# A change to a kernel

A Trainium2 kernel in Tile for eight cores. Each change is traced through the code before it is run; then its result is given, and at the end why.

## The inputs

From the reference program:

~~~python
kernel_name = 'mk_sandwich_d1_jaxref_r8_66b27e'
_drawn_inputs = setup_float32
def setup_float32(seed: int=0):
    np.random.seed(seed)
    _w = jnp.asarray
    def _L0_attn_setup():
        import jax, jax.numpy as jnp
        import numpy as np
        H = 16
        HD = 64
        W = 128
        G = 32
        EPS = 1e-06
        NEG = -1e+30
        key = jax.random.key(0)
        ks = jax.random.split(key, 7)
        B, S, D = (1, 1024, 128)
        inner = H * HD
        s = 0.02
        return {'x': jax.random.normal(ks[0], (B, S, D), jnp.float32), 'norm_w': jnp.ones((D,), jnp.float32), 'w_q': jax.random.normal(ks[1], (D, inner), jnp.float32) * s, 'w_k': jax.random.normal(ks[2], (D, inner), jnp.float32) * s, 'w_v': jax.random.normal(ks[3], (D, inner), jnp.float32) * s, 'w_out': jax.random.normal(ks[4], (inner, D), jnp.float32) * s, 'scorer_w': jax.random.normal(ks[5], (D, 1), jnp.float32) * s, 'scorer_b': jnp.zeros((1,), jnp.float32)}
    _L0_attn_in = _L0_attn_setup()
    def _L0_ffn_setup():
        import jax, jax.numpy as jnp
        import numpy as np
        NUM_EXPERTS = 8
        CAPACITY = 80
        key = jax.random.key(0)
        ks = jax.random.split(key, 5)
        D, E, F = (128, NUM_EXPERTS, 512)
        inputs = jax.random.normal(ks[0], (2, 256, D), dtype=jnp.float32)
        gate_w = jax.random.normal(ks[1], (D, E), dtype=jnp.float32) * 0.02
        gate_b = jnp.zeros((E,), dtype=jnp.float32)
        w1 = jax.random.normal(ks[2], (E, D, F), dtype=jnp.float32) * 0.02
        b1 = jnp.zeros((E, F), dtype=jnp.float32)
        w2 = jax.random.normal(ks[3], (E, F, D), dtype=jnp.float32) * 0.02
        b2 = jnp.zeros((E, D), dtype=jnp.float32)
        return {'inputs': inputs, 'gate_w': gate_w, 'gate_b': gate_b, 'w1': w1, 'b1': b1, 'w2': w2, 'b2': b2}
    _L0_ffn_in = _L0_ffn_setup()
    _d = {'L0_attn_x': _L0_attn_in['x'], 'L0_attn_norm_w': _L0_attn_in['norm_w'], 'L0_attn_w_q': _L0_attn_in['w_q'], 'L0_attn_w_k': _L0_attn_in['w_k'], 'L0_attn_w_v': _L0_attn_in['w_v'], 'L0_attn_w_out': _L0_attn_in['w_out'], 'L0_attn_scorer_w': _L0_attn_in['scorer_w'], 'L0_attn_scorer_b': _L0_attn_in['scorer_b'], 'L0_ffn_gate_w': _L0_ffn_in['gate_w'], 'L0_ffn_gate_b': _L0_ffn_in['gate_b'], 'L0_ffn_w1': _L0_ffn_in['w1'], 'L0_ffn_b1': _L0_ffn_in['b1'], 'L0_ffn_w2': _L0_ffn_in['w2'], 'L0_ffn_b2': _L0_ffn_in['b2']}
    _x0 = _d['L0_attn_x']
    _d['L0_attn_x'] = jax.random.normal(jax.random.fold_in(jax.random.key(0), 1), (1, 2048, 128), dtype=_x0.dtype)
    del _x0
    return _d
def setup_float32(seed=0):
    import zlib
    import numpy as np
    out = dict(_drawn_inputs(seed))
    spreads = {'L0_attn_norm_w': (1.0, 0.2),
     'L0_ffn_gate_b': (0.0, 0.1),
     'L0_ffn_b1': (0.0, 0.1),
     'L0_ffn_b2': (0.0, 0.1)}
    factors = {'L0_attn_w_q': 3.087, 'L0_attn_w_k': 3.775}
    for name, (base, spread) in spreads.items():
        noise = np.random.default_rng([zlib.crc32(name.encode()), seed]).standard_normal(out[name].shape)
        drawn = base * np.exp(spread * noise) if base else spread * noise
        out[name] = jnp.asarray(drawn.astype(out[name].dtype))
    for name, factor in factors.items():
        out[name] = (out[name] * factor).astype(out[name].dtype)
    return out
def setup_inputs():
    return {k: jnp.asarray(v).astype(jnp.bfloat16) for k, v in setup_float32(0).items()}
~~~

## The kernel

This version passes the check below.

~~~python
import concourse.bass as bass
from concourse import mybir
F32 = mybir.dt.float32
F16 = mybir.dt.float16
BF = mybir.dt.bfloat16
I32 = mybir.dt.int32
ALU = mybir.AluOpType
ACTF = mybir.ActivationFunctionType
AX = mybir.AxisListType
GROUPS = [list(range(8))]
NEG = -1.0e30
TINY = 1.1754943508222875e-38
def input_shard_spec():
    return {"L0_attn_x": (None, ("core_a", "core_b", "hbm"), None)}
def kernel(tc, ins, outs):
    nc = tc.nc
    v, s, g, pe, sp = nc.vector, nc.scalar, nc.gpsimd, nc.tensor, nc.sync
    x = ins["L0_attn_x"][0]
    out = outs[0]
    with tc.sbuf_pool(name="sb", bufs=1) as sb, \
         tc.psum_pool(name="pa", bufs=3) as pa, \
         tc.psum_pool(name="pb", bufs=2) as pb, \
         tc.manual_schedule(engines={mybir.EngineType.PE, mybir.EngineType.Activation, mybir.EngineType.DVE}):
        def T(shape, dt, name):
            return sb.tile(shape, dt, name=name)
        def PA(shape, dt=F32):
            return pa.tile(shape, dt, name="A", tag="A")
        def PB(shape, dt=F32):
            return pb.tile(shape, dt, name="B", tag="B")
        def mm(o_, l_, r_, start, stop=True):
            return pe.matmul(o_, lhsT=l_, rhs=r_, start=start, stop=stop, skip_group_check=True)
        xp = T([128, 2, 128], BF, "xp")
        sp.dma_start(out=xp[:], in_=x.rearrange("(p t) d -> p t d", t=2))
        nwc = T([128, 1], BF, "nwc")
        nwr = T([128, 128], BF, "nwr")
        swr = T([128, 128], BF, "swr")
        s.dma_start(out=nwr[:], in_=ins["L0_attn_norm_w"][:].unsqueeze(0).to_broadcast([128, 128]))
        sp.dma_start(out=swr[:], in_=ins["L0_attn_scorer_w"][:, :].rearrange("d o -> o d").to_broadcast([128, 128]))
        s.dma_start(out=nwc[:], in_=ins["L0_attn_norm_w"][:].unsqueeze(1))
        s.preload_act_table_set("natural_log_exp_and_others")
        gw = T([128, 8], BF, "gw")
        sp.dma_start(out=gw[:], in_=ins["L0_ffn_gate_w"][:, :])
        wk = T([128, 1024], BF, "wk")
        wq = T([128, 1024], BF, "wq")
        wv = T([128, 1024], BF, "wv")
        sp.dma_start(out=wk[:], in_=ins["L0_attn_w_k"][:, :])
        s.dma_start(out=wq[:], in_=ins["L0_attn_w_q"][:, :])
        sp.dma_start(out=wv[:], in_=ins["L0_attn_w_v"][:, :])
        gbr = T([128, 8], BF, "gbr")
        wob = T([128, 8, 128], BF, "wob")
        sp.dma_start(out=wob[:], in_=ins["L0_attn_w_out"][:, :].rearrange("(c p) d -> p c d", p=128))
        sp.dma_start(out=gbr[:], in_=ins["L0_ffn_gate_b"][:].unsqueeze(0).to_broadcast([128, 8]))
        b1 = T([128, 512], BF, "b1")
        b2 = T([80, 8, 128], BF, "b2")
        w1 = T([128, 8, 512], BF, "w1")
        w2 = T([128, 8, 4, 128], BF, "w2")
        eps5 = T([128, 1], F32, "eps5")
        g.memset(eps5[:], 1e-5)
        eps11 = T([128, 1], F32, "eps11")
        g.memset(eps11[:], 1e-11)
        warm_r = T([128, 512], F16, "warm_r")
        v.memset(warm_r[:], 0.0)
        one32 = T([128, 128], F32, "one32")
        v.memset(one32[:], 1.0)
        negt = T([128, 256], F32, "negt")
        v.memset(negt[:], -TINY)
        oneh = T([128, 128], F16, "oneh")
        v.memset(oneh[:], 1.0)
        oneb = T([128, 128], BF, "oneb")
        g.memset(oneb[:], 1.0)
        cand = T([16, 2, 66], F32, "cand")
        v.memset(cand[:], 0.0)
        kgbd = T([128, 8, 64], F16, "kgbd")
        v.memset(kgbd[:], 0.0)
        vg = T([128, 4, 65], F16, "vg")
        id32 = T([128, 128], F32, "id32")
        g.affine_select(out=id32[:], in_=one32[:], compare_op=ALU.is_equal, fill=0.0, base=0,
                        pattern=[[1, 128]], channel_multiplier=-1)
        idb = T([128, 128], BF, "idb")
        g.tensor_copy(out=idb[:], in_=id32[:])
        idh = T([128, 128], F16, "idh")
        g.tensor_copy(out=idh[:], in_=id32[:])
        tie = T([128, 2, 256], F32, "tie")
        for t in range(2):
            g.affine_select(out=tie[:, t], in_=negt[:], compare_op=ALU.is_gt, fill=0.0, base=t,
                            pattern=[[-1, 2], [-2, 128]], channel_multiplier=2)
        bias2 = T([128, 1], F32, "bias2")
        g.memset(bias2[:], 2.0)
        def iota32(shape, pattern, base, cm, name, dt=F32):
            t = T(shape, I32, name + "_i")
            g.iota(t[:], pattern=pattern, base=base, channel_multiplier=cm)
            f = T(shape, dt, name)
            g.tensor_copy(out=f[:], in_=t[:])
            return f
        z16 = T([128, 2, 129], F16, "z16")
        li_ = T([128, 2], I32, "li_")
        g.iota(li_[:], pattern=[[1, 2]], base=0, channel_multiplier=2)
        g.tensor_copy(out=z16[:, :, 128], in_=li_[:])
        slot4 = iota32([128, 4, 32], [[0, 4], [1, 32]], 0, 0, "slot4")
        pid_i = T([1, 1], I32, "pid_i")
        wp = PA([128, 512])
        for _ in range(8):
            mm(wp[:], warm_r[:, 0:128], warm_r[:], True)
        def rsqrt(dst, src, scale, bias, name):
            ln = T([128, 2], F32, name)
            s.activation(out=ln[:], in_=src, func=ACTF.Ln, scale=scale, bias=bias)
            s.activation(out=dst, in_=ln[:], func=ACTF.Exp, scale=-0.5)
            return ln
        def stats(src, name):
            st = T([128, 2, 6], F32, name + "_st")
            mv = T([128, 2, 2], F32, name + "_mv")
            for t in range(2):
                v.bn_stats(out=st[:, t], in_=src[:, t])
            for t in range(2):
                v.bn_aggr(out=mv[:, t], in_=st[:, t])
            return mv
        xTp = PA([128, 256], BF)
        for t in range(2):
            pe.transpose(xTp[:, t * 128:(t + 1) * 128], in_=xp[:, t], identity=idb[:])
        mvx = stats(xp, "xp")
        rz = T([128, 2], F32, "rz")
        rsqrt(rz[:], mvx[:, :, 1], 1.0 + 1e-6, eps11[:, 0:1], "lnz")
        rx = T([128, 2], F32, "rx")
        rsqrt(rx[:], mvx[:, :, 1], 1.0, eps5[:, 0:1], "lnrx")
        ws = T([128, 128], F32, "ws")
        v.tensor_tensor(out=ws[:], in0=nwr[:], in1=swr[:], op=ALU.mult)
        nmr = T([128, 2], F32, "nmr")
        jk = [T([128, 256], F32, "jk0"), T([128, 256], F32, "jk1")]
        dot = T([128, 2], F32, "dot")
        for t in range(2):
            v.scalar_tensor_tensor(out=jk[t][:, 0:128], in0=xp[:, t], scalar=mvx[:, t, 0:1], in1=ws[:], op0=ALU.subtract,
                                   op1=ALU.mult, accum_out=dot[:, t:t + 1])
            if t == 0:
                v.scalar_tensor_tensor(out=nmr[:], in0=mvx[:, :, 0], scalar=-1.0, in1=rz[:], op0=ALU.mult, op1=ALU.mult)
        sc = T([128, 2], F32, "sc")
        v.tensor_tensor(out=sc[:], in0=dot[:], in1=rz[:], op=ALU.mult)
        for t in range(2):
            s.activation(out=z16[:, t, 0:128], in_=xp[:, t], func=ACTF.Identity, scale=rz[:, t:t + 1], bias=nmr[:, t:t + 1])
        nw32 = T([128, 1], F32, "nw32")
        v.tensor_copy(out=nw32[:], in_=nwc[:])
        rp1 = PB([128, 256])
        for t in range(2):
            pe.transpose(rp1[:, t * 128:(t + 1) * 128], in_=sc[:, t:t + 1].to_broadcast([128, 128]), identity=id32[:])
        hTp = PB([128, 256], F16)
        for t in range(2):
            pe.transpose(hTp[:, t * 128:(t + 1) * 128], in_=z16[:, t, 0:128], identity=idh[:])
        hT = T([128, 256], F16, "hT")
        gw32 = T([128, 8], F32, "gw32")
        g.tensor_copy(out=gw32[:], in_=gw[:])
        s.activation(out=hT[:].rearrange("d (p t) -> d t p", t=2), in_=hTp[:].rearrange("d (t p) -> d t p", t=2),
                     func=ACTF.Copy, scale=nw32[:, 0:1])
        xT = T([128, 256], BF, "xT")
        s.copy(out=xT[:], in_=xTp[:])
        def ranks(rp, col, name):
            rk = T([128, 2], F32, name)
            for b in range(2):
                rk_i = v.scalar_tensor_tensor(out=jk[b][:].rearrange("p (t q) -> p t q", t=2), in0=rp, scalar=col(b),
                                              in1=tie[:, b].rearrange("p (t q) -> p t q", t=2), op0=ALU.subtract,
                                              op1=ALU.is_gt, accum_out=rk[:, b:b + 1])
            ranks.last = rk_i
            return rk
        pid = g.partition_id()
        g.store(pid_i[0:1, 0:1], pid)
        for _ in range(2):
            mm(wp[:], warm_r[:, 0:128], warm_r[:], True)
        rk1 = ranks(rp1[:].rearrange("p (t q) -> p t q", t=2), lambda b: sc[:, b:b + 1], "rk1")
        oh1 = T([128, 2, 32], F16, "oh1")
        v.tensor_tensor(out=oh1[:], in0=slot4[:, 0].unsqueeze(1).to_broadcast([128, 2, 32]), in1=rk1[:].unsqueeze(2).to_broadcast([128, 2, 32]), op=ALU.is_equal)
        oh1s = T([128, 2, 32], F32, "oh1s")
        v.tensor_tensor(out=oh1s[:], in0=slot4[:, 0].unsqueeze(1).to_broadcast([128, 2, 32]), in1=rk1[:].unsqueeze(2).to_broadcast([128, 2, 32]), op=ALU.is_equal)
        kT = T([128, 8, 256], F16, "kT")
        qT = T([128, 8, 256], F16, "qT")
        va = T([128, 2, 16, 65], F16, "va")
        g.memset(va[:, :, :, 64:65], 1.0)
        zero32 = T([128, 128], F32, "zero32")
        g.memset(zero32[:], 0.0)
        cmask = T([128, 128], BF, "cmask")
        g.affine_select(out=cmask[:], in_=zero32[:], compare_op=ALU.is_ge, fill=NEG,
                        base=0, pattern=[[1, 128]], channel_multiplier=-1)
        cm4 = cmask[:].unsqueeze(1).to_broadcast([128, 4, 128])
        PT = T([128, 2, 2, 2, 512], F16, "PT")
        def project(wt, dst, c4, *evac):
            p = PA([128, 4, 256])
            for c in range(4):
                cc_ = c4 * 4 + c
                mm(p[:, c], wt[:, cc_ * 128:(cc_ + 1) * 128], hT[:], c % 2 == 0)
            n_ = 4 // len(evac)
            es_ = [f(out=dst[:, c4 * 4 + n_ * i:c4 * 4 + n_ * i + n_], in_=p[:, n_ * i:n_ * i + n_]) for i, f in enumerate(evac)]
            if len(es_) == 2:
                tc.declare_no_dep(es_[1].ins, es_[0].ins, reason="separate banks")
        sps = {}
        def score_mm(hf, w):
            p = PA([128, 2, 512])
            sps[hf, w] = p
            for par in range(2):
                mm(p[:, par].rearrange("p (c q) -> p c q", c=4), idb[:], cm4, True, False)
            for c in range(4):
                cc_ = hf * 4 + c
                for par in range(2):
                    sl = slice(64 * par, 64 * par + 64)
                    mm(p[:, par, c * 128:(c + 1) * 128], kT[sl, cc_, w * 128:(w + 1) * 128],
                       qT[sl, cc_, w * 128:(w + 1) * 128], False)
        def score_exp(hf, w):
            s.activation(out=PT[:, w, hf], in_=sps[hf, w][:], func=ACTF.Exp, scale=0.125, bias=bias2[:, 0:1])
        vps = {}
        def value_mm(w):
            p = PA([128, 1024])
            vps[w] = p
            for c in range(2):
                mm(p[:, c * 512:(c + 1) * 512], hT[:, w * 128:(w + 1) * 128], wv[:, c * 512:(c + 1) * 512], True)
        def value_evac(w, c0, c1, evac):
            evac(out=va[:, w, c0:c1, 0:64], in_=vps[w][:].rearrange("p (h d) -> p h d", h=16)[:, c0:c1])
        project(wk, kT, 0, s.copy)
        project(wq, qT, 0, v.tensor_copy, s.copy)
        cpt = PB([128, 512])
        cp = cpt[0:16, 0:260].rearrange("p (b f) -> p b f", b=2)
        n = 0
        for b in range(2):
            for t in range(2):
                mm(cp[:, b, 0:129], oh1[:, t].rearrange("p (s b) -> p b s", b=2)[:, b], z16[:, t], n == 0, t == 1)
                n += 1
        for b in range(2):
            for t in range(2):
                mm(cp[:, b, 129:130], oh1s[:, t].rearrange("p (s b) -> p b s", b=2)[:, b], sc[:, t:t + 1], False, t == 1)
        for t in range(2):
            mm(cpt[:, 320:352], sc[:, t:t + 1].to_broadcast([128, 128]), oh1s[:, t], False, t == 1)
        gpp = PB([128, 3, 8])
        mm(gpp[:, 2], oneb[:], gw[:], True)
        for t in range(2):
            mm(gpp[:, t], xT[:, t * 128:(t + 1) * 128], gw[:], False)
        v.tensor_copy(out=cand[:].bitcast(F16)[:, :, 0:129], in_=cp[:, :, 0:129])
        v.tensor_copy(out=cand[:, :, 65:66], in_=cp[:, :, 129:130])
        candr = T([128, 32], F32, "candr")
        v.tensor_copy(out=candr[:], in_=cpt[:, 320:352])
        evs = T([128, 2, 66], F32, "evs")
        evr = T([128, 8, 32], F32, "evr")
        with tc.collective(replica_groups=GROUPS, shared_outs=[evs[:], evr[:]], sems=1) as cc:
            (recv,) = cc.sems
            inc = cc.remote_dma_broadcast_einops(evs[:].rearrange("p a b -> p (a b)"), cand[:].rearrange("p a b -> p (a b)"),
                                                 remote_sem=recv, repeat="R p f -> S (R p) f")
            inc += cc.remote_dma_broadcast_einops(evr[:], candr[:], remote_sem=recv, repeat="R p f -> S p R f")
            trig = [i for i in nc.cur_bb.bb.instructions if i.engine == mybir.EngineType.Pool][-1]
            cc.wait_inc(recv, inc, acquire=[evs[:], evr[:]])
        sg = T([128, 8], F32, "sg")
        v.tensor_copy(out=sg[:], in_=gpp[:, 2])
        nX8 = T([128, 2, 8], F32, "nX8")
        for t in range(2):
            v.scalar_tensor_tensor(out=nX8[:, t], in0=sg[:], scalar=mvx[:, t, 0:1], in1=gpp[:, t], op0=ALU.mult, op1=ALU.subtract)
        pid_f = T([1, 1], F32, "pid_f")
        v.tensor_copy(out=pid_f[:], in_=pid_i[:])
        project(wk, kT, 1, v.tensor_copy)
        project(wq, qT, 1, s.copy)
        score_mm(0, 0)
        score_exp(0, 0)
        pidp = PB([128, 1])
        mm(pidp[:], one32[0:1, :], pid_f[:], True)
        own = T([128, 1], F32, "own")
        v.tensor_copy(out=own[:], in_=pidp[:])
        with tc.issue_after(trig):
            pc_i = T([128, 1], I32, "pc_i")
            g.iota(pc_i[:], pattern=[[0, 1]], base=0, channel_multiplier=1)
            sb_i = T([128, 1], I32, "sb_i")
            v.tensor_scalar(out=sb_i[:], in0=pc_i[:], scalar1=4, scalar2=8, op0=ALU.arith_shift_right, op1=ALU.arith_shift_left)
            sb_f = T([128, 1], F32, "sb_f")
            v.tensor_copy(out=sb_f[:], in_=sb_i[:])
            rel = T([128, 1], F32, "rel")
            v.scalar_tensor_tensor(out=rel[:], in0=own[:], scalar=-256.0, in1=sb_f[:], op0=ALU.mult, op1=ALU.add)
            posq = iota32([128, 256], [[1, 256]], 0, 0, "posq")
            g.memset(vg[:, :, 64:65], 1.0)
            ev = evs[:].bitcast(F16)
            rows = evr[:].rearrange("p r (q b) -> p b (r q)", b=2)
            rk2 = ranks(rows, lambda b: evs[:, b, 65:66], "rk2")
            rank2_i = ranks.last
            score_mm(0, 1)
            score_exp(0, 1)
            value_mm(0)
            oh2 = T([128, 2, 4, 32], F16, "oh2")
            v.tensor_tensor(out=oh2[:].rearrange("p b j k -> p b (j k)"),
                            in0=slot4[:].rearrange("p j k -> p (j k)").unsqueeze(1).to_broadcast([128, 2, 128]),
                            in1=rk2[:].unsqueeze(2).to_broadcast([128, 2, 128]), op=ALU.is_equal)
            gi = T([128, 2], F16, "gi")
            v.tensor_scalar(out=gi[:], in0=ev[:, :, 128], scalar1=rel[:, 0:1], scalar2=None, op0=ALU.add)
            score_mm(1, 0)
            score_exp(1, 0)
            hgp = PB([128, 33])
            for b in range(2):
                mm(hgp[:, 0:32], ev[:, b, 0:128], oh2[:, b, 0], b == 0, b == 1)
            for b in range(2):
                mm(hgp[:, 32:33], oh2[:, b].rearrange("p j k -> p (j k)"), gi[:, b:b + 1], False, b == 1)
            value_evac(0, 0, 4, v.tensor_copy)
            score_mm(1, 1)
            score_exp(1, 1)
            hg = T([128, 32], F16, "hg")
            v.tensor_scalar(out=hg[:], in0=hgp[:, 0:32], scalar1=nw32[:, 0:1], scalar2=None, op0=ALU.mult)
            gic = T([128, 1], F32, "gic")
            v.tensor_copy(out=gic[:], in_=hgp[:, 32:33])
            gmask = T([128, 256], BF, "gmask")
            v.tensor_scalar(out=gmask[:], in0=posq[:], scalar1=gic[:, 0:1], scalar2=NEG, op0=ALU.is_lt, op1=ALU.mult)
            value_evac(0, 4, 8, v.tensor_copy)
            kgp = PB([128, 8, 32])
            for c in range(8):
                mm(kgp[:, c], wk[:, c * 128:(c + 1) * 128], hg[:], c == 0)
            vgp = PB([128, 4, 64])
            wv4 = wv[:].rearrange("p (a g b d) -> p a b g d", a=2, g=4, b=2)
            for j in range(4):
                mm(vgp[32 * j:32 * j + 32], hg[:], wv4[:, j // 2, j % 2], True)
            v.tensor_copy(out=kgbd[0:64, :, 0:32], in_=kgp[0:64])
            v.tensor_copy(out=kgbd[64:128, :, 32:64], in_=kgp[64:128])
            PG = T([128, 4, 256], F16, "PG")
            gm2 = gmask[:].unsqueeze(1).to_broadcast([128, 2, 256])
            pgp = PA([128, 4, 256])
            for hf in range(2):
                mm(pgp[:, 2 * hf:2 * hf + 2], idb[:], gm2, True, False)
            for gg in range(4):
                for k in range(2):
                    mm(pgp[64 * k:64 * k + 64, gg], kgbd[:, gg + 4 * k], qT[:, gg + 4 * k], False)
            for w in range(2):
                sl = slice(w * 128, w * 128 + 128)
                s.activation(out=PG[:, :, sl], in_=pgp[:, :, sl], func=ACTF.Exp, scale=0.125, bias=bias2[:, 0:1])
            v.tensor_copy(out=vg[:, :, 0:64], in_=vgp[:])
            value_evac(0, 8, 16, v.tensor_copy)
            value_mm(1)
            value_evac(1, 0, 16, s.copy)
            o16 = T([128, 2, 1024], F16, "o16")
            rl = T([128, 2, 4, 4], F32, "rl")
            oT = T([128, 8, 256], F16, "oT")
            pvt = {}
            pva = {}
            def pv_local(hf, w):
                if (hf, w) == (1, 0):
                    pvt[hf, w] = [PB([128, 260]), PB([128, 260])]
                else:
                    p = pva[hf, w] = PA([128, 2, 512])
                    pvt[hf, w] = [p[:, 0], p[:, 1]]
                for k in range(2):
                    for gg in range(4):
                        mm(pvt[hf, w][k][:, gg * 65:gg * 65 + 65], PT[:, w, hf, k, gg * 128:gg * 128 + 128], va[:, w, 8 * hf + 2 * gg + k], gg == 0, False)
            def pv_global(hf, w):
                for gg in range(4):
                    for k in range(2):
                        j = 2 * hf + k
                        sl = slice(32 * j, 32 * j + 32)
                        mm(pvt[hf, w][k][:, gg * 65:gg * 65 + 65], PG[sl, gg, w * 128:(w + 1) * 128], vg[sl, gg], False)
            def parts(hf, w):
                o_ = o16[:, w, hf * 512:(hf + 1) * 512].rearrange("p (g k d) -> p k g d", g=4, k=2)
                r_ = rl[:, w, hf * 2:hf * 2 + 2]
                if (hf, w) == (1, 0):
                    for k in range(2):
                        yield pvt[hf, w][k][:].rearrange("p (g d) -> p g d", g=4), r_[:, k], o_[:, k]
                else:
                    pv = pva[hf, w][:, :, 0:260].rearrange("p k (g d) -> p k g d", g=4)
                    yield pv, r_, o_
            def recip(hf, w):
                for pv, r_, o_ in parts(hf, w):
                    v.reciprocal(out=r_, in_=pv[..., 64])
            def normalise(hf, w):
                for pv, r_, o_ in parts(hf, w):
                    v.tensor_tensor(out=o_, in0=pv[..., 0:64], in1=r_.unsqueeze(len(r_.shape)).to_broadcast(list(o_.shape)), op=ALU.mult)
            def flip(hf, w, evac):
                if len(evac) == 2:
                    tp = PA([128, 2, 1024], F16)[:, :, 0:256].rearrange("p a (c q) -> p a c q", c=2)
                    for c in range(4):
                        cc_ = hf * 4 + c
                        pe.transpose(tp[:, c // 2, c % 2], in_=o16[:, w, cc_ * 128:(cc_ + 1) * 128], identity=idh[:])
                    es_ = [f(out=oT[:, hf * 4 + 2 * i:hf * 4 + 2 * i + 2, w * 128:(w + 1) * 128], in_=tp[:, i]) for i, f in enumerate(evac)]
                    tc.declare_no_dep(es_[1].ins, es_[0].ins, reason="separate banks")
                    return
                tp = (PA if (hf, w) == (0, 0) else PB)([128, 4, 128], F16)
                for c in range(4):
                    cc_ = hf * 4 + c
                    pe.transpose(tp[:, c], in_=o16[:, w, cc_ * 128:(cc_ + 1) * 128], identity=idh[:])
                evac[0](out=oT[:, hf * 4:hf * 4 + 4, w * 128:(w + 1) * 128], in_=tp[:])
            xc = T([128, 2, 128], F32, "xc")
            for t in range(2):
                g.tensor_scalar(out=xc[:, t], in0=xp[:, t], scalar1=mvx[:, t, 0:1], scalar2=None, op0=ALU.subtract)
            lnx = T([128, 2, 128], F32, "lnx")
            for t in range(2):
                g.tensor_scalar(out=lnx[:, t], in0=xc[:, t], scalar1=rx[:, t:t + 1], scalar2=None, op0=ALU.mult)
            vxe = T([128, 2], F32, "vxe")
            v.tensor_scalar(out=vxe[:], in0=mvx[:, :, 1], scalar1=1.0 + 1e-5, scalar2=None, op0=ALU.add)
            pv_local(0, 0)
            pv_local(1, 0)
            pv_global(0, 0)
            pv_global(1, 0)
            recip(0, 0)
            recip(1, 0)
            normalise(0, 0)
            normalise(1, 0)
            oT2 = oT[:].rearrange("p c (q t) -> p c t q", t=2)
            def project_out(hf):
                for t in range(2):
                    for c in range(4 * hf, 4 * hf + 4):
                        mm(a[:, t], oT2[:, c, t], wob[:, c], False, c == 7)
            pv_local(0, 1)
            pv_global(0, 1)
            recip(0, 1)
            normalise(0, 1)
            flip(0, 0, [s.copy])
            pv_local(1, 1)
            pv_global(1, 1)
            recip(1, 1)
            normalise(1, 1)
            flip(1, 0, [s.copy])
            a_ = PA([128, 2, 512])
            a = a_[:, :, 0:128]
            for t in range(2):
                mm(a[:, t], id32[:], lnx[:, t], True, False)
            flip(0, 1, [s.copy])
            flip(1, 1, [s.copy, v.tensor_copy])
            project_out(0)
            project_out(1)
            ew = T([128, 8], F32, "ew")
            for e in range(8):
                g.memset(ew[:, e:e + 1], 2.0 ** -e)
            triI = T([128, 128], F16, "triI")
            g.affine_select(out=triI[:], in_=oneh[:], compare_op=ALU.is_ge, fill=0.0,
                            base=0, pattern=[[1, 128]], channel_multiplier=-1)
            triS = T([128, 128], F16, "triS")
            g.affine_select(out=triS[:], in_=oneh[:], compare_op=ALU.is_gt, fill=0.0,
                            base=0, pattern=[[1, 128]], channel_multiplier=-1)
            eoff = T([128, 2, 8], F16, "eoff")
            eo_i = T([128, 2, 8], I32, "eo_i")
            g.iota(eo_i[:], pattern=[[0, 2], [256, 8]], base=-1, channel_multiplier=0)
            eo_f = T([128, 2, 8], F32, "eo_f")
            g.tensor_copy(out=eo_f[:], in_=eo_i[:])
            g.tensor_scalar(out=eoff[:], in0=eo_f[:], scalar1=1.0 / 128.0, scalar2=None, op0=ALU.mult)
            cslot = iota32([128, 8, 80], [[256, 8], [1, 80]], 0, 0, "cslot", F16)
            prow = iota32([128, 8], [[256, 8]], 0, 1, "prow")
            e256 = iota32([128, 8], [[256, 8]], 0, 0, "e256")
            rid = iota32([128, 8, 8], [[1, 8], [0, 8]], 0, 0, "rid")
            rlow = T([128, 8, 8], F32, "rlow")
            g.tensor_scalar(out=rlow[:], in0=rid[:], scalar1=own[:, 0:1], scalar2=None, op0=ALU.is_lt)
            g.memset(b1[:], 0.0)
            sp.dma_start(out=b2[:], in_=ins["L0_ffn_b2"][:, :].unsqueeze(0).to_broadcast([80, 8, 128]))
            sp.dma_start(out=b1[0:8], in_=ins["L0_ffn_b1"][:, :])
            after = mybir.DependencyInfo(mybir.DependencyClass.Sync, mybir.DependencyReason.DATA)
            for h in range(4):
                ld = sp.dma_start(out=w1[:, 2 * h:2 * h + 2], in_=ins["L0_ffn_w1"][2 * h:2 * h + 2].rearrange("e d f -> d e f"))
                tc.add_manual_dep(ld.ins, rank2_i.ins.name, after, reason="leave the queues to the exchange")
            for h in range(4):
                ld = sp.dma_start(out=w2[:, 2 * h:2 * h + 2], in_=ins["L0_ffn_w2"][2 * h:2 * h + 2].rearrange("e (p c) d -> p e c d", c=4))
                tc.add_manual_dep(ld.ins, rank2_i.ins.name, after, reason="leave the queues to the exchange")
            selx = T([128, 640], F16, "selx")
            sely = T([128, 640], F16, "sely")
            g.memset(selx[:], 1.0)
            g.affine_select(out=sely[:], in_=selx[:], compare_op=ALU.is_ge, fill=0.0, base=0,
                            pattern=[[1, 640]], channel_multiplier=-80)
            g.affine_select(out=selx[:], in_=sely[:], compare_op=ALU.is_ge, fill=0.0, base=79,
                            pattern=[[-1, 640]], channel_multiplier=80)
        as_ = T([128, 2, 128], F32, "as_")
        sta = T([128, 2, 6], F32, "sta")
        mva = T([128, 2, 2], F32, "mva")
        c1_ = s.copy(out=as_[:, 1], in_=a[:, 1])
        b0_ = v.bn_stats(out=sta[:, 0], in_=a[:, 0])
        c0_ = s.copy(out=as_[:, 0], in_=a[:, 0])
        b1_ = v.bn_stats(out=sta[:, 1], in_=a[:, 1])
        tc.declare_no_dep(b0_.ins, c1_.ins, reason="separate banks")
        tc.declare_no_dep(b1_.ins, c0_.ins, reason="separate banks")
        for t in range(2):
            v.bn_aggr(out=mva[:, t], in_=sta[:, t])
        wp = PB([128, 512])
        for k in range(1):
            mm(wp[:], warm_r[:, 0:128], warm_r[:], True)
        aTp = PB([128, 256])
        for t in (1, 0):
            pe.transpose(aTp[:, t * 128:(t + 1) * 128], in_=as_[:, t], identity=id32[:])
        aT = T([128, 256], F32, "aT")
        s.copy(out=aT[:], in_=aTp[:])
        ra = T([128, 2], F32, "ra")
        lna = rsqrt(ra[:], mva[:, :, 1], 1.0, eps5[:, 0:1], "lna")
        ra2 = T([128, 2], F32, "ra2")
        s.activation(out=ra2[:], in_=lna[:], func=ACTF.Exp, scale=-1.0)
        gap = PB([128, 2, 8])
        for t in range(2):
            mm(gap[:, t], aT[:, t * 128:(t + 1) * 128], gw32[:], t == 0)
        c2 = T([128, 2], F32, "c2")
        for t in range(2):
            v.scalar_tensor_tensor(out=jk[t][:, 0:128], in0=a[:, t], scalar=2.0 / 128.0, in1=xc[:, t], op0=ALU.mult, op1=ALU.mult,
                                   accum_out=c2[:, t:t + 1])
        v1 = T([128, 2], F32, "v1")
        v2 = T([128, 2], F32, "v2")
        v.scalar_tensor_tensor(out=v2[:], in0=ra2[:], scalar=-1e-5, in1=vxe[:], op0=ALU.mult, op1=ALU.add)
        v.tensor_tensor(out=v1[:], in0=c2[:], in1=ra[:], op=ALU.mult)
        v.tensor_tensor(out=v1[:], in0=v1[:], in1=v2[:], op=ALU.add)
        r1 = T([128, 2], F32, "r1")
        rsqrt(r1[:], v1[:], 1.0, 0.0, "lnr")
        s.preload_act_table_set("gelu_apprx_tanh_and_others")
        ng = T([128, 2, 8], F32, "ng")
        nL = T([128, 2, 8], F32, "nL")
        for t in range(2):
            v.scalar_tensor_tensor(out=ng[:, t], in0=sg[:], scalar=mva[:, t, 0:1], in1=gap[:, t], op0=ALU.mult, op1=ALU.subtract)
        for t in range(2):
            v.scalar_tensor_tensor(out=nL[:, t], in0=ng[:, t], scalar=ra[:, t:t + 1], in1=nX8[:, t], op0=ALU.mult, op1=ALU.add)
        u = T([128, 2, 128], F32, "u")
        nb = T([128, 2], F32, "nb")
        nbr = T([128, 2], F32, "nbr")
        nlg = T([128, 2, 8], F32, "nlg")
        def u_(t):
            v.scalar_tensor_tensor(out=u[:, t], in0=a[:, t], scalar=ra[:, t:t + 1], in1=xc[:, t], op0=ALU.mult, op1=ALU.add)
        v.scalar_tensor_tensor(out=nb[:], in0=mva[:, :, 0], scalar=-1.0, in1=ra[:], op0=ALU.mult, op1=ALU.mult)
        for t in range(2):
            v.scalar_tensor_tensor(out=nlg[:, t], in0=nL[:, t], scalar=r1[:, t:t + 1], in1=gbr[:], op0=ALU.mult, op1=ALU.subtract)
        v.tensor_tensor(out=nbr[:], in0=nb[:], in1=r1[:], op=ALU.mult)
        u_(0)
        mn = T([128, 2], F32, "mn")
        v.tensor_reduce(out=mn[:], in_=nlg[:], axis=AX.X, op=ALU.min)
        eqw = T([128, 2, 8], F32, "eqw")
        e2 = T([128, 2], F32, "e2")
        for t in range(2):
            v.scalar_tensor_tensor(out=eqw[:, t], in0=nlg[:, t], scalar=mn[:, t:t + 1], in1=ew[:], op0=ALU.is_equal, op1=ALU.mult,
                                   accum_out=e2[:, t:t + 1])
        m1 = T([128, 2, 8], F16, "m1")
        for t in range(2):
            v.tensor_scalar(out=m1[:, t], in0=eqw[:, t], scalar1=2.0, scalar2=e2[:, t:t + 1], op0=ALU.mult, op1=ALU.is_gt)
        u_(1)
        t16 = T([128, 2, 128], F16, "t16")
        for t in range(2):
            s.activation(out=t16[:, t], in_=u[:, t], func=ACTF.Identity, scale=r1[:, t:t + 1], bias=nbr[:, t:t + 1])
        w1v = w1[:].rearrange("p e (f c) -> p e c f", c=4)
        b1v = b1[:].rearrange("p (f c) -> p c f", c=4)
        hh = T([128, 4, 4, 160], F16, "hh")
        yb = T([128, 8, 128], F16, "yb")
        hps = [None] * 4
        def bias1(u_):
            hps[u_] = PA([128, 2, 512])
            for c in range(4):
                mm(hps[u_][:, c // 2, (c % 2) * 160:(c % 2) * 160 + 160], b1v[:, c], selx[:, u_ * 160:(u_ + 1) * 160], c % 2 == 0, False)
        def ffn1(u_):
            for c in range(4):
                for k in range(2):
                    e = 2 * u_ + k
                    o0 = (c % 2) * 160 + k * 80
                    mm(hps[u_][:, c // 2, o0:o0 + 80], w1v[:, e, c], xd[:, e * 80:(e + 1) * 80], False)
            s.activation(out=hh[:, u_].rearrange("p (a b) n -> p a (b n)", a=2), in_=hps[u_][:, :, 0:320], func=ACTF.Gelu_apprx_tanh)
        def ffn2(u_):
            y2 = (PB if u_ == 0 else PA)([128, 2, 128])
            for k in range(2):
                e = 2 * u_ + k
                for c in range(4):
                    mm(y2[0:80, k], hh[:, u_, c, k * 80:(k + 1) * 80], w2[:, e, c], k == 0 and c == 0, c == 3)
            e0 = 2 * u_
            v.tensor_tensor(out=yb[0:80, e0:e0 + 2], in0=y2[0:80], in1=b2[:, e0:e0 + 2], op=ALU.add)
        bias1(0)
        bias1(1)
        for k in range(5):
            mm(wp[:], warm_r[:, 0:128], warm_r[:], True)
        cum = PB([128, 2, 8])
        mm(cum[:], oneh[:], eoff[:], True, False)
        mm(cum[:, 0], triI[:], m1[:, 0], False, False)
        mm(cum[:, 1], triI[:], m1[:, 0], False, False)
        mm(cum[:, 0], triS[:], m1[:, 1], False)
        mm(cum[:, 1], triI[:], m1[:, 1], False)
        cnt = PB([128, 8])
        for t in range(2):
            mm(cnt[:], oneh[:], m1[:, t], t == 0, t == 1)
        slot = T([128, 2], F32, "slot")
        for t in range(2):
            v.scalar_tensor_tensor(out=jk[t][:, 0:8], in0=cum[:, t], scalar=1.0, in1=m1[:, t], op0=ALU.mult, op1=ALU.mult,
                                   accum_out=slot[:, t:t + 1])
        oh = T([128, 2, 640], F16, "oh")
        cs_ = cslot[:].rearrange("p e j -> p (e j)")
        xd = T([128, 640], F16, "xd")
        for hf in range(2):
            for t in range(2):
                sl = slice(hf * 320, hf * 320 + 320)
                v.tensor_scalar(out=oh[:, t, sl], in0=cs_[:, sl], scalar1=slot[:, t:t + 1], scalar2=None, op0=ALU.is_equal)
        cnts = T([128, 8], F32, "cnts")
        v.tensor_copy(out=cnts[:], in_=cnt[:])
        for hf in range(2):
            xdp = PB([128, 320])
            for t in range(2):
                mm(xdp[:], t16[:, t], oh[:, t, hf * 320:(hf + 1) * 320], t == 0, t == 1)
            if hf:
                v.tensor_copy(out=xd[:, 320:640], in_=xdp[:])
            else:
                s.copy(out=xd[:, 0:320], in_=xdp[:])
        call = T([128, 8, 8], F32, "call")
        with tc.collective(replica_groups=GROUPS, shared_outs=[call[:]], sems=1) as cc:
            (recv,) = cc.sems
            inc = cc.remote_dma_broadcast_einops(call[:], cnts[:], remote_sem=recv, repeat="R p f -> S p R f")
            trig2 = [i for i in nc.cur_bb.bb.instructions if i.engine == mybir.EngineType.Pool][-1]
            cc.wait_inc(recv, inc, acquire=[call[:]])
        ffn1(0)
        ffn1(1)
        srp = PB([128, 256])
        for t in range(2):
            pe.transpose(srp[:, t * 128:(t + 1) * 128], in_=slot[:, t:t + 1].to_broadcast([128, 128]), identity=id32[:])
        srow = T([128, 256], F16, "srow")
        v.tensor_copy(out=srow[:], in_=srp[:])
        bias1(2)
        ffn1(2)
        cb = T([128, 8, 256], F16, "cb")
        with tc.issue_after(trig2):
            x1 = T([128, 2, 128], F32, "x1")
            for t in range(2):
                g.tensor_scalar(out=x1[:, t], in0=u[:, t], scalar1=nb[:, t:t + 1], scalar2=mvx[:, t, 0:1], op0=ALU.add, op1=ALU.add)
            for e in range(8):
                eng = g if e in (6, 7) else v
                eng.tensor_scalar(out=cb[0:80, e], in0=srow[0:80], scalar1=prow[0:80, e:e + 1], scalar2=None, op0=ALU.is_equal)
        bias1(3)
        ffn1(3)
        s.preload_act_table_set("natural_log_exp_and_others")
        d = T([128, 2, 8], F32, "d")
        v.tensor_tensor(out=d[:], in0=nlg[:], in1=mn[:].unsqueeze(2).to_broadcast([128, 2, 8]), op=ALU.subtract)
        ex = T([128, 2, 8], F32, "ex")
        s.activation(out=ex[:], in_=d[:], func=ACTF.Exp, scale=-1.0)
        ffn2(0)
        ffn2(1)
        cl = T([128, 8, 8], F32, "cl")
        v.tensor_tensor(out=cl[:], in0=call[:], in1=rlow[:], op=ALU.mult)
        off = T([128, 8], F32, "off")
        v.tensor_reduce(out=off[:], in_=cl[:].rearrange("p r e -> p e r"), axis=AX.X, op=ALU.add)
        ffn2(2)
        yp = PB([128, 2, 128])
        def combine(es_):
            for e in es_:
                for t in range(2):
                    mm(yp[:, t], cb[0:80, e, t * 128:(t + 1) * 128], yb[0:80, e], t == 0 and e == 0, e == 7)
        ffn2(3)
        combine(range(2))
        combine(range(2, 8))
        v.tensor_tensor(out=off[:], in0=off[:], in1=e256[:], op=ALU.subtract)
        gps = T([128, 2], F32, "gps")
        for t in range(2):
            v.scalar_tensor_tensor(out=jk[t][:, 0:8], in0=off[:], scalar=slot[:, t:t + 1], in1=m1[:, t], op0=ALU.add, op1=ALU.mult,
                                   accum_out=gps[:, t:t + 1])
        es = T([128, 2], F32, "es")
        v.tensor_reduce(out=es[:], in_=ex[:], axis=AX.X, op=ALU.add)
        epsg = T([128, 2], F32, "epsg")
        v.scalar_tensor_tensor(out=epsg[:], in0=es[:], scalar=1e-5, in1=es[:], op0=ALU.mult, op1=ALU.mult)
        keep = T([128, 2], F32, "keep")
        v.tensor_scalar(out=keep[:], in0=gps[:], scalar1=79.5, scalar2=None, op0=ALU.is_lt)
        mvy = stats(yp, "y")
        lny = T([128, 2], F32, "lny")
        for t in range(2):
            s.activation(out=lny[:, t:t + 1], in_=mvy[:, t, 1:2], func=ACTF.Ln, scale=1.0, bias=epsg[:, t:t + 1])
        ry = T([128, 2], F32, "ry")
        s.activation(out=ry[:], in_=lny[:], func=ACTF.Exp, scale=-0.5)
        yc = T([128, 2, 128], F32, "yc")
        ob = T([128, 2, 128], BF, "ob")
        for t in range(2):
            v.tensor_scalar(out=yc[:, t], in0=yp[:, t], scalar1=mvy[:, t, 0:1], scalar2=keep[:, t:t + 1],
                            op0=ALU.subtract, op1=ALU.mult)
        for t in range(2):
            v.scalar_tensor_tensor(out=ob[:, t], in0=yc[:, t], scalar=ry[:, t:t + 1], in1=x1[:, t], op0=ALU.mult, op1=ALU.add)
        oall = T([128, 8, 256], BF, "oall")
        with tc.collective(replica_groups=GROUPS, shared_outs=[oall[:]], sems=1) as cc:
            (recv,) = cc.sems
            inc = cc.remote_dma_broadcast_einops(oall[:], ob[:].rearrange("p t d -> p (t d)"), remote_sem=recv, repeat="R p f -> S p R f")
            cc.wait_inc(recv, inc, acquire=[oall[:]])
        sp.dma_start(out=out[0].rearrange("(r p t) d -> p r (t d)", r=8, t=2), in_=oall[:])
~~~

## The check

Each version is built for the chip and then run in the instruction-level simulator with its race detector on. The run must end, and the outputs must be finite and agree with the reference within bounds. A version can fail by a data race, a semaphore race, a deadlock, NaN or inf, wrong values, a read of memory that it has not written, or a refusal by the build. The simulator fills memory that was never written with NaN and refuses most reads of bytes that still belong to an earlier tile. Tile gives a tile its slot at its first write; tiles of one tag take their slots in the order in which the code first writes them, while other ready work may be reordered; a deadlock over slots is found when the kernel is built.

## Change 1, to the kernel above

~~~diff
--- before.py
+++ after.py
@@ -9,6 +9,8 @@
 AX = mybir.AxisListType
 GROUPS = [list(range(8))]
 NEG = -1.0e30
+RL_LO = 1.0e4
+RL_HI = 1.0 / 0.05
 TINY = 1.1754943508222875e-38
 def input_shard_spec():
     return {"L0_attn_x": (None, ("core_a", "core_b", "hbm"), None)}
@@ -406,9 +408,85 @@
             for t in range(2):
                 mm(a[:, t], id32[:], lnx[:, t], True, False)
             flip(0, 1, [s.copy])
+            okc = T([128, 2], F32, "okc")
+            rlf = rl[:].rearrange("p w k g -> p (w k g)")
+            v.scalar_tensor_tensor(out=jk[0][:, 0:32], in0=rlf, scalar=RL_LO, in1=rlf, op0=ALU.max, op1=ALU.is_equal,
+                                   accum_out=okc[:, 0:1])
+            v.scalar_tensor_tensor(out=jk[1][:, 0:32], in0=rlf, scalar=RL_HI, in1=rlf, op0=ALU.min, op1=ALU.is_equal,
+                                   accum_out=okc[:, 1:2])
             flip(1, 1, [s.copy, v.tensor_copy])
+            okp = PB([128, 1])
+            for k in range(2):
+                mm(okp[0:1], okc[:, k:k + 1], one32[:, 0:1], k == 0, k == 1)
+            bad = T([1, 1], I32, "bad")
+            v.tensor_scalar(out=bad[:], in0=okp[0:1], scalar1=-1.0, scalar2=float(2 * 128 * 32), op0=ALU.mult, op1=ALU.add)
             project_out(0)
             project_out(1)
+            engs = (mybir.EngineType.PE, mybir.EngineType.Activation, mybir.EngineType.DVE)
+            unsafe = nc.values_load(bad[0:1, 0:1], engines=engs, min_val=0, max_val=2 * 128 * 32,
+                                    skip_runtime_bounds_check_because="a count of at most 2 * 128 * 32")
+            fba = PA([128, 2, 512])
+            fbb = PB([128, 256])
+            fbt = PB([128, 4, 128], F16)
+            nmx = T([128, 2], F32, "nmx")
+            sm = T([128, 4], F32, "sm")
+            sms = T([128, 2], F32, "sms")
+            mq = T([128, 160], F32, "mq")
+            sS = T([128, 2, 160], F32, "sS")
+            kcat = T([128, 8, 160], F16, "kcat")
+            p16 = T([128, 2, 128], F16, "p16")
+            g16 = T([128, 128], F16, "g16")
+            pT = T([128, 3, 128], F16, "pT")
+            def shifted(w):
+                ws_ = slice(w * 128, w * 128 + 128)
+                v.memset(g16[:], 0.0)
+                v.tensor_copy(out=kcat[:, :, 0:128], in_=kT[:, :, ws_])
+                for k in range(2):
+                    sl = slice(64 * k, 64 * k + 64)
+                    v.tensor_copy(out=kcat[sl, :, 128:160], in_=kgbd[sl, :, 32 * k:32 * k + 32])
+                mm(fbb[:, 0:128], cmask[:], idb[:], True)
+                mm(fbb[:, 128:160], gmask[:, ws_], idb[:, 0:32], False)
+                s.copy(out=mq[:], in_=fbb[:, 0:160])
+                for c in range(8):
+                    for k in range(2):
+                        sl = slice(64 * k, 64 * k + 64)
+                        mm(fba[:, k, 0:160], qT[sl, c, ws_], kcat[sl, c], True)
+                    v.tensor_tensor(out=sS[:], in0=fba[:, :, 0:160], in1=mq[:].unsqueeze(1).to_broadcast([128, 2, 160]), op=ALU.add)
+                    v.tensor_reduce(out=nmx[:], in_=sS[:], axis=AX.X, op=ALU.max)
+                    v.tensor_scalar(out=nmx[:], in0=nmx[:], scalar1=-0.125, scalar2=None, op0=ALU.mult)
+                    for k in range(2):
+                        s.activation(out=p16[:, k], in_=sS[:, k, 0:128], func=ACTF.Exp, scale=0.125, bias=nmx[:, k:k + 1],
+                                     accum_out=sm[:, k:k + 1])
+                        g0 = 64 * (c // 4) + 32 * k
+                        s.activation(out=g16[:, g0:g0 + 32], in_=sS[:, k, 128:160], func=ACTF.Exp, scale=0.125, bias=nmx[:, k:k + 1],
+                                     accum_out=sm[:, 2 + k:3 + k])
+                    v.tensor_tensor(out=sms[:], in0=sm[:, 0:2], in1=sm[:, 2:4], op=ALU.add)
+                    v.reciprocal(out=sms[:], in_=sms[:])
+                    for k in range(2):
+                        pe.transpose(fbt[:, k], in_=p16[:, k], identity=idh[:])
+                    pe.transpose(fbt[:, 2], in_=g16[:], identity=idh[:])
+                    s.copy(out=pT[:], in_=fbt[:, 0:3])
+                    for k in range(2):
+                        j = 2 * (c // 4) + k
+                        js = slice(32 * j, 32 * j + 32)
+                        mm(fbb[:, 0:64], pT[:, k], va[:, w, 2 * c + k, 0:64], True, False)
+                        mm(fbb[:, 0:64], pT[js, 2], vg[js, c % 4, 0:64], False)
+                        v.tensor_scalar(out=o16[:, w, c * 128 + k * 64:c * 128 + k * 64 + 64], in0=fbb[:, 0:64],
+                                        scalar1=sms[:, k:k + 1], scalar2=None, op0=ALU.mult)
+            with tc.If(unsafe != 0, preferred_fallthrough_block=False):
+                shifted(0)
+            with tc.If(unsafe != 0, preferred_fallthrough_block=False):
+                shifted(1)
+                for w in range(2):
+                    for hf in range(2):
+                        for c in range(4):
+                            cc_ = hf * 4 + c
+                            pe.transpose(fbt[:, c], in_=o16[:, w, cc_ * 128:(cc_ + 1) * 128], identity=idh[:])
+                        s.copy(out=oT[:, hf * 4:hf * 4 + 4, w * 128:(w + 1) * 128], in_=fbt[:])
+                for t in range(2):
+                    mm(a[:, t], id32[:], lnx[:, t], True, False)
+                project_out(0)
+                project_out(1)
             ew = T([128, 8], F32, "ew")
             for e in range(8):
                 g.memset(ew[:, e:e + 1], 2.0 ** -e)
~~~

### Trace

1. Hunks in order.
 - Constants: `RL_LO = 1.0e4`, `RL_HI = 1.0 / 0.05` (20).
 - After `flip(0, 1, ...)`: new `okc` [128,2], two DVE counts over `rl`, scratch in `jk[0]`, `jk[1]`.
 - After `flip(1, 1, ...)`: `okp` (tag B, one bank), two matmuls, `bad` [1,1] int32.
 - After the two `project_out` calls: `unsafe` loaded into registers of PE, ACT and DVE. `fba` takes tag A (two banks), `fbb` and `fbt` tag B (one bank each); ten small SBUF tiles are added.
 - `shifted(w)`, and two `tc.If` blocks that rewrite `o16`, `oT` and `a`. No explicit semaphore is added.

2. Which way does the branch go? The first count is `max(rl, 1e4) == rl`, true only for rl >= 10000. `rl` is the reciprocal of a sum of exp(0.125 s + 2) that includes the diagonal key, so on ordinary values none qualifies and `okc[:, 0]` is 0. The second counts rl <= 20, normally 32 per partition. The total is then 4096 and `bad` = 8192 - 4096 = 4096. Unless every `rl` reached 10000, which the second test would then reject, the total cannot be 8192. The fallback therefore always runs, and the result depends on it.

3. Are all 32 entries of `rl` written first? `r_ = rl[:, w, hf * 2:hf * 2 + 2]` for (0,0), (1,0), (0,1), (1,1) covers w 0..1 and index 0..3, four entries each: 32. All four `recip` calls precede the count on DVE. `accum_out` has the same form as in `ranks`.

4. `okp[0:1]`: lhsT [128,1], rhs [128,1], output one partition, k=0 starting and k=1 accumulating. Only partition 0 is written and only `okp[0:1]` is read. The counts are small integers, exact in fp32; 0..8192 fits the declared bounds.

5. Could the slots deadlock? Pool B has two. Its order near the change is `flip(1,0)`, `flip(0,1)`, `okp`, `fbb`, `fbt`, `wp`, `aTp`. `okp` takes the slot freed by `s.copy` of `flip(1,0)`; `fbb` and `fbt` need the slots of `flip(0,1)` and `okp`, both read out before the branch. `wp` needs `fbb` released, after its last use in the second block. Pool A has three slots: `a_`, the `flip(1,1)` tile, `fba`. `bias1(0)` and `bias1(1)` reuse the latter two while `a_` stays live. Three pairs plus two single banks is 8 banks. First writes inside the block come as `fbb`, `fba`, `fbt`, consistent with the code's order per tag.

6. Masks in `shifted(0)`. `mm(fbb[:, 0:128], cmask[:], idb[:], True)` yields cmask.T, [query, key], with NEG where key > query. `gmask[:, ws_]` against `idb[:, 0:32]` yields [query, slot] for slots 0..31. It has no start flag, but the first matmul cleared the bank's bits, so columns 128:160 are overwritten, as the Trainium skill's PSUM page describes. `s.copy` reads 0:160, all written.

7. Keys. `kcat[:, :, 0:128]` takes the local window; for k=0 rows 0:64 take `kgbd` columns 0:32, for k=1 rows 64:128 take 32:64. Those are exactly the blocks written from `kgp`. Thus `kcat` is full before `mm(fba[:, k, 0:160], qT[sl, c, ws_], kcat[sl, c], True)`: 64 by 128 against 64 by 160. Do the two row tiles hit one bank? k selects a 512-column half of `fba`, so each has its own bank.

8. Softmax at c=0. `sS` adds `mq` with NEG unscaled, then 0.125 applies to all. The row maximum includes the finite diagonal, so `nmx` is finite, exp is at most 1 and masked entries become 0. `sm[:, 0:2]` and `sm[:, 2:4]` are written by the four accumulator outputs before their addition; the sum is normally about 1 or more, so the reciprocal is finite. The vector operation reading PSUM has only one PSUM tensor input, `fba`.

9. Is `g16` fully written before its transpose? `v.memset(g16[:], 0.0)` covers it. c=0: columns 0:32 and 32:64; c=3: the same; c=7: 64:96 and 96:128. Old columns remain from earlier trips, but the product reads only `pT[js, 2]` with 32j = g0, so they are harmless.

10. Values. Head 2c+k has j = 2*(c//4)+k and g = c%4. `wv4` splits heads as (a, g, b), and `vgp` row block j holds a=j//2, b=j%2. c=0,k=0: j=0,g=0, head 0. c=5,k=1: j=3,g=1, head 11. c=7,k=1: j=3,g=3, head 15. These agree with `va[:, w, 2 * c + k, 0:64]` and the `o16` columns c*128+k*64.

11. Accumulation in `fbb[:, 0:64]`: local starts, global adds, DVE reads, then k=1 starts again. Different row tiles in one bank can collide if concurrent, per the Trainium skill. Here the first matmul uses all 128 rows and so overlaps the 32-row tile; they share row groups, and matmuls complete in program order. Reads by another engine are bank-tracked dependencies under Tile.

12. `fbt` receives fp16 transposes of even width; `fbt[:, 0:3]` is written before its copy. In the second block all four pieces are written before `in_=fbt[:]`. Dtypes match across each transpose and identity.

13. Output accumulation. The earlier `project_out` calls leave sums in `a`. The second block issues `mm(a[:, t], id32[:], lnx[:, t], True, False)` for t=0,1; the two halves of `a_` are separate banks, so each start resets only its own. `project_out` then adds c=0..7 from the rewritten `oT`. The old sum is overwritten, not doubled. Later readers of `a` follow the block.

14. Control flow. Every instruction inside the blocks is on PE, ACT or DVE, matching `engs`. Pool and SP contribute none, so they need no register. `trig2` is found from the block current after its own collective, so it is a later Pool instruction. The earlier `trig` and `rank2_i` are referenced by instructions now written beyond the branches: `tc.add_manual_dep(ld.ins, rank2_i.ins.name, ...)`. How the builder treats such an edge across a branch is not shown by these lines.

15. Space. `kcat` 2560, `sS` 1280, `pT` 768, `mq` 640, `p16` 512, `g16` 256 and a few scalars are about 6 KiB per partition; the large existing tiles leave ample room below 208 KiB.

16. Weighing: no traced access fails. The strange threshold forces the alternative attention, which computes the same softmax with a row maximum subtracted. The riskiest new access is the rewrite of `a`; its start flag `True` on both banks closes it. Remaining doubt lies in the branch and the edges across it. The forecast is a pass.

Verdict before the run: it passes the check (chance of passing: 71 in 100).

### Result

The version passed the check.

## Why change 1 passed

A near version deadlocked:

~~~text
concourse.bass_interp.DeadlockException: Deadlock detected!
Tile A_593 (needed by I-584, BassTileConditionalBlock from kernel.py::477) is waiting for a slot of tag 'A' (without tag= or offset=, a tile's tag is its name) of pool 'pa' (bufs=3); only 1 of that tag's slots is held (by A_530), but this control-flow block can't start until as many are free as its body uses.
If the tiles on a line above must be live at the same time, raise bufs= for their tag or give some of them another tag.
Core 0, ins I-793, BassTileConditionalBlock from kernel.py::479 deadlocked waiting for instruction I-683, InstMatmult from kernel.py::467 to complete in instruction I-793
[cut]
~~~

From that version to this one (the hunks that bear on the fault; one other is left out):

~~~diff
--- before.py
+++ after.py
@@ -426,4 +426,7 @@
             unsafe = nc.values_load(bad[0:1, 0:1], engines=engs, min_val=0, max_val=2 * 128 * 32,
                                     skip_runtime_bounds_check_because="a count of at most 2 * 128 * 32")
+            fba = PA([128, 2, 512])
+            fbb = PB([128, 256])
+            fbt = PB([128, 4, 128], F16)
             nmx = T([128, 2], F32, "nmx")
             sm = T([128, 4], F32, "sm")
@@ -442,14 +445,12 @@
                     sl = slice(64 * k, 64 * k + 64)
                     v.tensor_copy(out=kcat[sl, :, 128:160], in_=kgbd[sl, :, 32 * k:32 * k + 32])
-                mp = PB([128, 160])
-                mm(mp[:, 0:128], cmask[:], idb[:], True)
-                mm(mp[:, 128:160], gmask[:, ws_], idb[:, 0:32], False)
-                s.copy(out=mq[:], in_=mp[:])
+                mm(fbb[:, 0:128], cmask[:], idb[:], True)
+                mm(fbb[:, 128:160], gmask[:, ws_], idb[:, 0:32], False)
+                s.copy(out=mq[:], in_=fbb[:, 0:160])
                 for c in range(8):
-                    sp_ = PA([128, 2, 512])
                     for k in range(2):
                         sl = slice(64 * k, 64 * k + 64)
-                        mm(sp_[:, k, 0:160], qT[sl, c, ws_], kcat[sl, c], True)
-                    v.tensor_tensor(out=sS[:], in0=sp_[:, :, 0:160], in1=mq[:].unsqueeze(1).to_broadcast([128, 2, 160]), op=ALU.add)
+                        mm(fba[:, k, 0:160], qT[sl, c, ws_], kcat[sl, c], True)
+                    v.tensor_tensor(out=sS[:], in0=fba[:, :, 0:160], in1=mq[:].unsqueeze(1).to_broadcast([128, 2, 160]), op=ALU.add)
                     v.tensor_reduce(out=nmx[:], in_=sS[:], axis=AX.X, op=ALU.max)
                     v.tensor_scalar(out=nmx[:], in0=nmx[:], scalar1=-0.125, scalar2=None, op0=ALU.mult)
@@ -481,5 +480,8 @@
                 for w in range(2):
                     for hf in range(2):
-                        flip(hf, w, [s.copy])
+                        for c in range(4):
+                            cc_ = hf * 4 + c
+                            pe.transpose(fbt[:, c], in_=o16[:, w, cc_ * 128:(cc_ + 1) * 128], identity=idh[:])
+                        s.copy(out=oT[:, hf * 4:hf * 4 + 4, w * 128:(w + 1) * 128], in_=fbt[:])
                 for t in range(2):
                     mm(a[:, t], id32[:], lnx[:, t], True, False)
~~~

The easiest place to break was the PSUM slots used inside `tc.If`. The near run's message gives the rule that decides the case: a control-flow block "can't start until as many are free as its body uses".

Pool `pa` has three slots. `a_` holds one across both blocks, because `a` is read afterwards, so it is the one holder that the message prints, A_530. In the near version the body called `sp_ = PA([128, 2, 512])` on each of eight trips. With one of three slots held, two were free and the block still could not start, so its body counts as using all three, while only two could ever be free. I-584 therefore waited for ever for tag 'A', although only one slot was held. The second block's `flip(0, 0)` also drew a `PA` tile.

Here `fba = PA([128, 2, 512])` is made once, before the blocks, and all sixteen passes (eight per `shifted`) reuse it. The first block needs one A slot with `a_` live, and the second adds none. `fbb` and `fbt` fill the two B slots, whose earlier tiles, of `flip(0, 1)` and `okp`, are read by `s.copy` and by the `bad` computation before the branch. The explicit transposes into `fbt` replace `flip`.

The near failure came at build, so nothing reached a chip.

The trace in hindsight. Step 5 decided it: `a_`, the `flip(1,1)` tile and `fba` fit three A slots, and `fbb`, `fbt` fit two B slots already read out. It reasoned from order and release and did not name the rule that a block waits for all its slots at its start.

One count in step 1 is false: "ten small SBUF tiles are added"; that place adds nine (`nmx`, `sm`, `sms`, `mq`, `sS`, `kcat`, `p16`, `g16`, `pT`), eleven with `okc` and `bad`.

Step 14 left open the manual edges to `rank2_i` across the branch; the pass settles that the build accepts them. By step 2's count `bad` is 4096, so the fallback's values were checked too.

To carry over. When a change puts PSUM tiles inside a Tile `If`, count per tag the slots its body takes, plus those held by tiles live across the block, against `bufs`; allocating per loop trip can make the body claim the whole tag.
